# Cross-attention with softmax and residual, using Winograd-style block products

A Trainium2 kernel in Tile, and a series of changes to it. Each change is traced through the code, then its result is given.

The kernel treats eight batches one after another; `period(s, n, nn, nnn)` does the products of batch `s` while the scores, maxima and exponentials of batch `n` are woven in between. Scores lie in `n.e[h]` as four tiles of 2 x 128 keys by 512 queries; a column maximum `top[h]` is taken out, `Exp` is applied, and sums, reciprocals and `rden[h]` scale the results `s.y`. Block products are formed by a seven-product scheme, in which ScalarE copies seed PSUM banks, VectorE forms the sums, and some additions are accumulating DMAs. PSUM is split into four rotating banks of tag "s" and the single-slot tags "a0", "a1", "c0" and "c1"; most SBUF tags have one slot. Tile derives all semaphores from the traced order of reads and writes, so correctness rests on that order, on slot reuse and on how often each helper is called.

## The inputs

The reference program's inputs, by name, type and shape:

~~~text
x: float32 [8, 512, 1024]
ctx_2048: float32 [8, 512, 1024]
L0_xattn_Wq: float32 [64, 512]
L0_xattn_bq: float32 [64]
L0_xattn_Wk: float32 [64, 512]
L0_xattn_bk: float32 [64]
L0_xattn_Wv: float32 [512, 512]
L0_xattn_bv: float32 [512]
~~~

## The kernel

This version passes the check below. Parts that the changes do not touch are left out, as marked.

~~~python
from contextlib import ExitStack
import concourse.bass as bass
import concourse.tile as tile
from concourse import mybir
from concourse.bass import ts
from concourse.bass_isa import ReduceOp
from concourse._compat import with_exitstack
F32 = mybir.dt.float32
AF = mybir.ActivationFunctionType
ALU = mybir.AluOpType
@with_exitstack
def kernel_body(
    ctx: ExitStack,
    tc: tile.TileContext,
    x1: bass.AP,
    x2: bass.AP,
    x2T: bass.AP,
    x1h: bass.AP,
    x2h: bass.AP,
    wqk: bass.AP,
    wvT: bass.AP,
    out: bass.AP,
):
    nc = tc.nc
    P = 128
    B, C, N = x1.shape
    D = 64
    CT = C // P
    H = 512
    MH = N // P // 2
    WARM = 7
    lo, hi = slice(0, D), slice(D, 2 * D)
    const = ctx.enter_context(tc.tile_pool(name="const", bufs=1))
    sb = ctx.enter_context(tc.tile_pool(name="sb", bufs=1))
    dram = ctx.enter_context(
        tc.tile_pool(name="dram", bufs=2, space=bass.MemoryType.DRAM)
    )
    ps_s = ctx.enter_context(
        tc.tile_pool(name="ps_s", bufs=4, space=bass.MemoryType.PSUM)
    )
    ps_a = ctx.enter_context(
        tc.tile_pool(name="ps_a", bufs=1, space=bass.MemoryType.PSUM)
    )
    wqk_sb = const.tile([P, 2, wqk.shape[2]], F32, name="wqk_sb")
# ... lines 45 to 47 left out
    w = {
        k: const.tile([P, 2, C // 2], F32, name=f"w_{k}")
# ... lines 50 to 86 left out
    def load_x(s, x):
        s.x = sb.tile([P, CT, N], F32, tag="x", name=f"x_{s.b}_{x.tensor.name}")
        for c in range(CT):
            nc.sync.dma_start(s.x[:, c, :], x[s.b, ts(c, P), :])
    def load_a(s, *ks):
        for k in ks:
            s.a[k] = sb.tile(
                [P, MH, C // 2], F32, tag=f"a{k}", name=f"a{k}_{s.b}", bufs=1 + (k[0] == "2")
            )
            nc.sync.dma_start(s.a[k], x2T[s.b, int(k[0]) - 1, int(k[1]) - 1])
    def sum_a(s, *ks):
        for k in ks:
            if k != "S3":
                s.a[k] = sb.tile([P, MH, C // 2], F32, tag=f"a{k}", name=f"a{k}_{s.b}")
        left_sums(s.a, *ks)
    def copied_s4(s):
        s.a["S4"] = sb.tile([P, MH, C // 2], F32, tag="aS4", name=f"aS4_{s.b}")
        nc.scalar.mul(s.a["S4"], s.a["S2"], -1.0)
    def add_s4(s):
        nc.gpsimd.dma_start(s.a["S4"], x2T[s.b, 0, 1], accum_op=ALU.add)
    def begin_s1(s):
        s.a["S1"] = sb.tile([P, MH, C // 2], F32, tag="aS1", name=f"aS1_{s.b}")
        nc.scalar.mul(s.a["S1"], s.a["22"], -1.0)
    def end_s1(s):
        nc.gpsimd.dma_start(s.a["S1"], x2T[s.b, 1, 0], accum_op=ALU.add)
    def negate(s, k):
        if k == "S2":
            s.a[k] = sb.tile([P, MH, C // 2], F32, tag="aS2", name=f"aS2_{s.b}")
# ... lines 115 to 117 left out
    def add_11(s, k):
        nc.gpsimd.dma_start(s.a[k], x2T[s.b, 0, 0], accum_op=ALU.add)
    def project(s, nm, w_sb, bank=None):
        if bank:
            ps = ps_a.tile([P, H], F32, tag=bank, name=f"ps_{nm}_{s.b}")
        else:
            ps = ps_s.tile([P, H], F32, tag="s", name=f"ps_{nm}_{s.b}")
# ... lines 125 to 134 left out
    def queries(s, bank=None):
        ps = project(s, "q", wq_sb, bank)
        s.q = sb.tile([P, N], F32, tag="q", name=f"q_{s.b}", bufs=2)
# ... lines 138 to 146 left out
    def keys(s, bank=None):
        ps = project(s, "k", wk_sb, bank)
        s.k = sb.tile([P, H], F32, tag="k", name=f"k_{s.b}")
        nc.scalar.activation(s.k, ps, AF.Identity, bias=bk_sb)
    def scores(s, h, i, bank=None, parts=(slice(0, 512),)):
        if i == 0:
            s.e[h] = sb.tile([P, 2, MH, H], F32, tag=f"e{h}", name=f"e_{s.b}_{h}")
        e = s.e[h]
        name = f"{s.b}_{h}_{i}"
        ps = [
            ps_a.tile([P, H], F32, tag=f"{bank}{g}", name=f"ps_s{bank}{g}_{name}")
            if bank else ps_s.tile([P, H], F32, tag="s", name=f"ps_s{g}_{name}")
            for g in range(2)
        ]
        def score(n):
            for g, r in ((0, lo), (1, hi)):
                nc.tensor.matmul(
                    ps[g][:, n], s.k[r, ts(i, P)], s.q[r, ts(h, H)][:, n], start=True, stop=True
                )
        for n in parts:
            score(n)
        def copy(*halves):
            for g in halves or range(2):
                nc.scalar.copy(e[:, g, i, :], ps[g])
        copy.ps, copy.score = ps, score
        return copy
    def fold(s, h, i, kind, op):
        e = s.e[h]
        if i == 1:
            tag = "r" if (kind, s.b, h) == ("sum", 0, 0) else "fold"
            s.mx[h] = sb.tile([P, 2, H], F32, tag=tag, name=f"{kind}_{s.b}_{h}")
        f = s.mx[h]
        nc.vector.tensor_tensor(f, e[:, :, 0, :] if i == 1 else f, e[:, :, i, :], op)
# ... lines 180 to 183 left out
    def fold_halves(s, h, op):
        f = s.mx[h]
        nc.vector.tensor_tensor(f[:, 0, :], f[:, 0, :], f[:, 1, :], op)
    def highest(s, h, halves=True):
        if halves:
            fold_halves(s, h, ALU.max)
        s.top[h] = sb.tile([P, H], F32, tag="top", name=f"top_{s.b}_{h}", bufs=2)
        nc.gpsimd.partition_all_reduce(s.top[h], s.mx[h][:, 0, :], P, ReduceOp.max)
    def total(s, h):
        fold_halves(s, h, ALU.add)
        reduce_total(s, h)
    def total_0(s):
        s.mx[0] = f = sb.tile([P, 2, H], F32, tag="fold", name=f"sum_{s.b}_0")
# ... lines 197 to 199 left out
        s.den[0] = sb.tile([P, H], F32, tag="den", name=f"den_{s.b}_0", bufs=2)
        nc.gpsimd.partition_all_reduce(s.den[0], f[:, 0, :], P, ReduceOp.add)
        s.few[0] = sb.tile([D, 2, H // P], F32, tag="fews", name=f"fews_{s.b}", bufs=2)
# ... lines 203 to 205 left out
    def sum_1(s):
        t = s.t["T3"]
        s.mx[1] = sb.tile([P, 2, H], F32, tag="fold", name=f"sum_{s.b}_1")
        nc.vector.tensor_tensor(s.mx[1], t[:, 0:2, :], t[:, 2:4, :], ALU.add)
        fold_halves(s, 1, ALU.add)
    def total_1(s):
        sum_1(s)
        reduce_total(s, 1)
    def reduce_total(s, h):
        s.den[h] = sb.tile([P, H], F32, tag="den", name=f"den_{s.b}_{h}", bufs=2)
        nc.gpsimd.partition_all_reduce(s.den[h], s.mx[h][:, 0, :], P, ReduceOp.add)
        s.few[h] = sb.tile([P, H // P], F32, tag="few", name=f"few_{s.b}_{h}", bufs=2)
# ... lines 218 to 220 left out
    def invert(s, h):
        few = s.few[h]
        s.row[h] = row = dram.tile([1, H], F32, tag="row", name=f"row_{s.b}_{h}")
# ... lines 224 to 227 left out
        nc.vector.reciprocal(few, few)
        nc.gpsimd.dma_start(to, few)
    def spread(s, h):
        s.rden[h] = s.den[h]
        queue = nc.sync if s.b >= B - 2 else nc.gpsimd
        queue.dma_start(s.rden[h], s.row[h].broadcast_to([P, H]))
    def shares(s, h):
        invert(s, h)
        spread(s, h)
    def first_exponentials(s, g, i):
        e = s.e[0][:, g, i, :]
        nc.vector.tensor_tensor(e, e, s.top[0], ALU.subtract)
        nc.scalar.activation(e, e, AF.Exp)
    def lower(s, h, i, op=ALU.subtract):
        e = s.e[h][:, :, i, :]
        top = s.top[h].unsqueeze(1).to_broadcast([P, 2, H])
        nc.vector.tensor_tensor(e, e, top, op)
    def turn_top(s):
        nc.scalar.mul(s.top[0], s.top[0], -1.0)
    def lower_late(s):
        top = s.top[0].unsqueeze(1).to_broadcast([P, 2, H])
        nc.gpsimd.dma_start(s.e[0][:, :, 3, :], top, accum_op=ALU.add)
    def copy_22(s, j):
        if j == 0:
            s.y["22"] = sb.tile([P, 2, H], F32, tag="y22", name=f"y22_{s.b}")
        nc.scalar.copy(s.y["22"][:, j, :], s.bank["a", j])
    def lowers(s, h, of, to):
        for i in range(of, to):
            lower(s, h, i)
            yield
    def exponential(s, h, i):
        e = s.e[h][:, :, i, :]
        nc.scalar.activation(e, e, AF.Exp)
    def exponentials(s, h, i):
        lower(s, h, i)
        exponential(s, h, i)
    def right_sums(t, k):
# ... lines 265 to 271 left out
    def open_t(s):
        for n in ("T1", "T2"):
            s.t[n] = sb.tile([P, MH, H], F32, tag=f"e{n}", name=f"e{n}_{s.b}")
# ... lines 275 to 277 left out
    def copy_t4(s, parts=(0, 2)):
        if parts[0] == 0:
            s.t["T4"] = sb.tile([P, MH, H], F32, tag="eT4", name=f"eT4_{s.b}")
        t4 = s.t["T4"]
        for i in parts:
            nc.scalar.mul(t4[:, i : i + 2, :], s.t["21"][:, i : i + 2, :], -1.0)
    def add_t4(s):
        t4 = s.t["T4"]
        for i in (0, 2):
            nc.gpsimd.dma_start(t4[:, i : i + 2, :], s.t["T2"][:, i : i + 2, :], accum_op=ALU.add)
    def begin_t1(s, i):
        nc.scalar.mul(s.t["T1"][:, i : i + 2, :], s.t["22"][:, i : i + 2, :], -1.0)
    def end_t1(s):
        for i in (0, 2):
            nc.gpsimd.dma_start(
                s.t["T1"][:, i : i + 2, :], s.t["T2"][:, i : i + 2, :], accum_op=ALU.add
            )
    def sum_t3(s, i):
        t3 = s.t["T3"][:, i : i + 2, :]
        nc.gpsimd.dma_start(t3, s.t["22"][:, i : i + 2, :], accum_op=ALU.add)
    def copy_u6(s, j):
        if j == 0:
            s.tmp[6] = sb.tile([P, 2, H], F32, tag="u6", name=f"uy6_{s.b}")
        nc.scalar.copy(s.tmp[6][:, j, :], s.bank["a", j])
    def copy_u1(s, j):
        if j == 0:
            s.tmp[1] = sb.tile([P, 2, H], F32, tag="y22" if s.six or s.b == B - 1 else "yT1", name=f"uy1_{s.b}")
        nc.scalar.copy(s.tmp[1][:, j, :], s.bank["a", j])
    def sum_e(s, *ks):
        order = [(k, i) for i in (0, 2) for k in ks]
        for k, i in order if s.b == 0 else sorted(order):
            right_sums({n: v[:, i : i + 2, :] for n, v in s.t.items()}, k)
    def half_sums(s, part, *ks):
        for k in ks:
            right_sums({n: v[:, part, :] for n, v in s.t.items()}, k)
    def parts_6(s, k0):
# ... lines 314 to 322 left out
        s.tmp[6] = sb.tile([P, 2, H], F32, tag="u6", name=f"uy6_{s.b}")
# ... lines 324 to 327 left out
    def keys_parts(s):
        ps = ps_s.tile([P, H], F32, tag="s", name=f"ps_k_{s.b}")
        s.k = sb.tile([P, H], F32, tag="k", name=f"k_{s.b}")
# ... lines 331 to 339 left out
    def sum_y(s, k):
        y = s.y
        if k == "T2":
            for n in ("T1", "T2", "T4"):
                y[n] = sb.tile([P, 2, H], F32, tag=f"y{n}", name=f"y{n}_{s.b}")
            nc.vector.tensor_tensor(y["T2"], y["11"], y["T3"], ALU.add)
        else:
            nc.vector.tensor_tensor(y[k], y["22" if k == "T1" else "21"], y["T2"], ALU.subtract)
    def copy_yt4(s, *halves):
        for j in halves or (slice(0, 2),):
            nc.scalar.mul(s.y["T4"][:, j], s.y["T2"][:, j], -1.0)
    HALVES = left, right = slice(0, H // 2), slice(H // 2, H)
    MULT = {
# ... lines 353 to 360 left out
    def o_bank(s, bank):
        return {"a": "c", "c": "a"}[bank] if s.b == B - 1 else bank
    def multiply(s, stage, i, left, right, n_k, hook=None, rows=range(2)):
# ... lines 364 to 369 left out
        for j in rows:
            if opens:
                s.bank[bank, j] = ps_a.tile(
# ... lines 373 to 384 left out
            if i in (1, 6, 5):
                if j == 0:
                    s.tmp[i] = sb.tile([P, 2, H], F32, tag=f"u{i}", name=f"u{stage}{i}_{s.b}")
# ... lines 388 to 390 left out
    def multiply_o1(s):
        for j in range(2):
            s.bank["p", j] = ps = ps_s.tile([P, H], F32, tag="s", name=f"ps_o1{j}_{s.b}")
# ... lines 394 to 397 left out
            s.bank["a", j] = a = ps_a.tile([P, H], F32, tag=f"a{j}", name=f"ps_oa{j}_{s.b}_1")
            nc.scalar.copy(a, ps)
    LEFT = (
# ... lines 401 to 405 left out
    def weave(*streams):
        streams = list(streams)
        while streams:
            for stream in list(streams):
                if next(stream, "end") == "end":
                    streams.remove(stream)
# ... lines 412 to 415 left out
    def in_turn(*streams):
        for stream in streams:
            yield from stream
    LEFT_SUM = (
# ... lines 420 to 424 left out
    def left_stream(s, i, x, tag):
        v = {f"{p + 1}{q + 1}": x[:, ts(q, MH // 2), ts(p, P)] for p in range(2) for q in range(2)}
        sums = sb.tile([P, 4, MH // 2, P], F32, tag=tag, name=f"aI{i}_{s.b}")
        s.inner[i] = v
        for z, (k, x, y, op) in enumerate(LEFT_SUM if i in (1, 2) else LEFT):
            v[k] = sums[:, z]
            nc.vector.tensor_tensor(v[k], v[x], v[y], op)
            yield
    def inner_left(s, i, x, tag):
        weave(left_stream(s, i, x, tag))
    def right_stream(s, i, x, *tags):
        half = x.shape[1] // 2
        v = {f"{q + 1}{r + 1}": x[:, ts(q, half), ts(r, H // 2)] for q in range(2) for r in range(2)}
        last = 4 // len(tags)
        shape = [P, last, half, H // 2]
        sums = [
            sb.tile(shape, F32, tag=t, name=f"eI{i}{t}_{s.b}") if isinstance(t, str) else t for t in tags
        ]
        if i in (1, 2):
            for z, k in enumerate(("T1", "T2", "T4", "T3")):
                v[k] = sums[z // last][:, z % last]
            s.inner[i, "t"], s.inner[i, "m"] = v, sums[-1][:, last - 2 : last]
            sums_t = (
                ("T1", "12", "11", ALU.subtract),
                ("T3", "22", "12", ALU.add),
                ("T2", "T3", "11", ALU.subtract),
                ("T4", "21", "T2", ALU.subtract),
            )
            for k, x, y, op in sums_t if i == 1 else sums_t[1:3] + sums_t[:1] + sums_t[3:]:
                nc.vector.tensor_tensor(v[k], v[x], v[y], op)
                yield
            return
        both, t2, t4 = sums[0][:, 0:2], sums[-1][:, last - 2], sums[-1][:, last - 1]
        part = x.rearrange("p (q k) (r n) -> p q k r n", q=2, r=2)
        nc.vector.tensor_tensor(
            both, part[:, :, :, 1, :], part[:, 0].rearrange("p k r n -> p r k n"), ALU.subtract
        )
        s.inner[i, "t"] = v | {"T1": both[:, 0], "T3": both[:, 1], "T2": t2, "T4": t4}
        yield
        nc.vector.tensor_tensor(t2, both[:, 0], v["22"], ALU.subtract)
        yield
        nc.vector.tensor_tensor(t4, v["21"], t2, ALU.add)
        yield
    def inner_right(s, i, x, *tags):
        weave(right_stream(s, i, x, *tags))
    def inner_product(s, i, z, ps, opens, *copies):
# ... lines 471 to 483 left out
    def inner_parts(s, i):
        ks = ("third", "chain") if i in ((1, 6, 7) if s.six else (2, 7)) else ("chain", "third")
        of = {k: ps_s.tile([P, H], F32, tag="s", name=f"ps_i{i}{k}_{s.b}")[:, left] for k in ks}
        return of["chain"], of["third"]
    def left_values(i, k):
        x = w[k]
        inner_w[i] = v = {f"{p + 1}{q + 1}": x[:, q : q + 1, ts(p, P)] for p in range(2) for q in range(2)}
        sums = const.tile([P, 4, 1, P], F32, name=f"w_I{k}")
# ... lines 492 to 499 left out
    def multiply_573(s):
        s.inner["o7"], s.inner["o3"] = inner_w["o7"], inner_w["o3"]
        a = [ps_a.tile([P, H], F32, tag=f"a{j}", name=f"ps_oa{j}_{s.b}_7") for j in range(2)]
        chain, third = inner_parts(s, "o7")
        d = [ps_s.tile([P, H], F32, tag="s", name=f"ps_od{j}_{s.b}_3") for j in range(2)]
        for j in range(2):
            s.bank["a", j], s.bank["d", j] = a[j], d[j]
        v = sb.tile([P, H], F32, tag="top", name=f"vo73_{s.b}", bufs=2)
        v7, v3, copy = v[:, left], v[:, right], nc.scalar.copy
        u5 = s.tmp[5] = sb.tile([P, 2, H], F32, tag="u5", name=f"uo5_{s.b}")
# ... lines 510 to 530 left out
        for x in ORDER573:
# ... lines 532 to 546 left out
            elif x[0] == 4:
                part, k = divmod(x[1], 2)
                if x[1] == 2:
                    s.bank["last"] = last = ps_a.tile([P, H], F32, tag="c0", name="ps_last")
# ... lines 551 to 578 left out
    def join_o6(s):
        (a0, a1), m1 = (s.bank["a", 0], s.bank["a", 1]), s.m1
        nc.vector.tensor_tensor(a1, a1, m1[:, 1, :], ALU.add)
        nc.vector.tensor_tensor(a0, a0, m1[:, 0, :], ALU.add)
    def copy_o6(s):
        s.tmp[6] = sb.tile([P, 2, H], F32, tag="u6", name=f"uo6_{s.b}")
        for j in (1, 0):
            nc.scalar.copy(s.tmp[6][:, j, :], s.bank["a", j])
# ... lines 587 to 590 left out
    def multiply_all_573(s, hook):
        s.inner["o7"], s.inner["o3"] = inner_w["o7"], inner_w["o3"]
        (a0, a1), copy = (s.bank["a", 0], s.bank["a", 1]), nc.scalar.copy
        chain_3 = ps_s.tile([P, H], F32, tag="s", name=f"ps_io3chain_{s.b}")[:, left]
        v = sb.tile([P, H], F32, tag="top", name=f"vo73_{s.b}", bufs=2)
        v7, v3 = v[:, left], v[:, right]
        u3 = s.tmp[3] = sb.tile([P, 2, H], F32, tag="r", name=f"uo3_{s.b}")
# ... lines 598 to 603 left out
        c0, c1 = (ps_a.tile([P, H], F32, tag=f"c{j}", name=f"ps_oc{j}_{s.b}_7") for j in range(2))
        s.bank["c", 0], s.bank["c", 1] = c0, c1
        u5 = s.tmp[5] = sb.tile([P, 2, H], F32, tag="u5", name=f"uo5_{s.b}")
# ... lines 607 to 620 left out
        for i, z in ORDER_573:
# ... lines 622 to 632 left out
            hook((i, z))
        def complete(b1, v):
            b = b1.rearrange("p (a n) -> p a n", a=2)
            nc.vector.tensor_tensor(b, b, v.unsqueeze(1).to_broadcast([P, 2, H // 2]), ALU.add)
        s.complete = lambda: complete(c1, v7), lambda: complete(u3[:, 1, :], v3)
    def multiply_57(s, hook):
        s.inner["o7"] = inner_w["o7"]
        on, fresh = o_bank(s, "a"), o_bank(s, "c")
        bank = [ps_a.tile([P, H], F32, tag=f"{fresh}{j}", name=f"ps_o{fresh}{j}_{s.b}_7") for j in range(2)]
        s.bank[fresh, 0], s.bank[fresh, 1] = b0, b1 = bank
        chain, third = inner_parts(s, "o7")
        if s.one:
            v = sb.tile([P, H], F32, tag="top", name=f"vo7_{s.b}", bufs=2)[:, left]
        else:
            v = sb.tile([P, 2, H], F32, tag="aI3", name=f"vo7_{s.b}")[:, 0, left]
        s.tmp[5] = sb.tile([P, 2, H], F32, tag="u5", name=f"uo5_{s.b}")
# ... lines 649 to 681 left out
    def multiply_seeded(s, i, v_tag, hooks={}, bank=None):
        bank = bank or MULT[i][2]
        def fresh(j):
            s.bank[bank, j] = ps = ps_a.tile(
                [P, H], F32, tag=f"{bank}{j}", name=f"ps_y{bank}{j}_{s.b}_{i}"
            )
            return ps
        b0 = fresh(0)
        if s.six and i == 2:
            chain = ps_s.tile([P, H], F32, tag="s", name=f"ps_i{i}chain_{s.b}")[:, left]
            third = s.third
        else:
            chain, third = s.parts if s.six and i == 6 else inner_parts(s, i)
        if s.six and i == 1:
            s.third = third
            v = s.v1 = sb.tile([P, H // 2], F32, tag="v1", name=f"v1_{s.b}")
        elif v_tag == "top" or s.b == B - 1 and v_tag == "r":
            v = sb.tile([P, H], F32, tag="top", name=f"v{i}_{s.b}", bufs=2)[:, left]
        else:
            v = sb.tile([P, 2, H], F32, tag=v_tag, name=f"v{i}_{s.b}")[:, 0, left]
        seeded = s.six and i in (2, 6, 5)
        if seeded and i == 5:
            nc.scalar.copy(third, s.v6)
        def step(z, ps, opens, out=None, of=None):
            inner_product(s, i, z, ps, opens)
            if out is not None:
                nc.scalar.copy(out, of)
            if z in hooks:
                hooks[z]()
        step(1, chain, True, b0[:, left], chain)
        step(7, third, not seeded, v, third)
        if s.six and i == 6:
            s.v6 = v
        b1 = fresh(1)
        step(6, chain, False, b1[:, left], chain)
        step(2, b0[:, left], False)
        step(5, chain, False, b0[:, right], chain)
        step(4, b1[:, left], False, b1[:, right], chain)
        step(3, b0[:, right], False)
        def complete(b1=b1):
            b = b1.rearrange("p (a n) -> p a n", a=2)
            nc.vector.tensor_tensor(b, b, v.unsqueeze(1).to_broadcast([P, 2, H // 2]), ALU.add)
        return complete
    def begin_6(s):
        s.parts = inner_parts(s, 6)
        nc.scalar.copy(s.parts[1], s.v1)
    ORDER41 = (
        (4, 1), ("o1", 7), ("o1", 1), (4, 7), (4, 6), ("o1", 6), (4, 2),
        ("o1", 2), ("o1", 4), ("o1", 5), (4, 5), ("o1", 3), (4, 4), (4, 3),
    )
    ORDER41_6 = (
        (4, 1), (4, 7), (4, 6), (4, 2, 0), ("o1", 7), ("o1", 1), (4, 2, 1), (4, 5, 0),
        ("o1", 6), ("o1", 2), (4, 5, 1), ("o1", 4), ("o1", 5), (4, 4), ("o1", 3), (4, 3),
    )
    ORDER41_7 = (
        (4, 1), (4, 7), ("o1", 7), ("o1", 1), (4, 6), ("o1", 6), ("o1", 2),
        (4, 2), (4, 5), ("o1", 4), ("o1", 5), (4, 4), ("o1", 3), (4, 3),
    )
    ORDER41_3 = (
        *ORDER41[:-2], (4, 4), ("o6", 1), (4, 3), ("o6", 6), ("o6", 7), ("o6", 2), ("o6", 4), ("o6", 5),
    )
    def multiply_41(s, hook=None):
        s.inner["o1"] = inner_w["o1"]
        last = s.b == B - 1
        *inner, four0, four1 = (
            ps_s.tile([P, H], F32, tag="s", name=f"ps_i4{k}_{s.b}")
            for k in (() if last else ("third", "chain") if s.three else ("chain", "third")) + ("b0", "b1")
        )
        if s.three:
            inner.reverse()
            s.inner["o6"] = inner_w["o6"]
        to, grow = "ac" if last else "ca"
        c, a = (
            [ps_a.tile([P, H], F32, tag=f"{k}{j}", name=f"ps_o{k}{j}_{s.b}_1") for j in range(2)] for k in (to, grow)
# ... lines 756 to 759 left out
        if last:
            v = sb.tile([P, H], F32, tag="top", name=f"v41_{s.b}", bufs=2)
        else:
            v = sb.tile([P, 2, H], F32, tag="r", name=f"v41_{s.b}")[:, 0]
        v4, v1, copy = v[:, left], v[:, right], nc.scalar.copy
        c0, c1, f0, f1 = ([x[:, left], x[:, right]] for x in (*c, four0, four1))
        if last:
            chain = f0[1]
            steps = {
# ... lines 769 to 795 left out
        }
        def complete(b1, v):
            b = b1.rearrange("p (a n) -> p a n", a=2)
            nc.vector.tensor_tensor(b, b, v.unsqueeze(1).to_broadcast([P, 2, H // 2]), ALU.add)
# ... lines 800 to 805 left out
        for i, z, *ks in order:
            if (i, z) == ("o6", 1):
                chain_6 = ps_s.tile([P, H], F32, tag="s", name=f"ps_io6chain_{s.b}")[:, left]
# ... lines 809 to 813 left out
            elif (i, z) == ("o6", 7):
                s.third = third_6 = ps_s.tile([P, H], F32, tag="s", name=f"ps_io6third_{s.b}")[:, left]
                s.v6o = sb.tile([P, H // 2], F32, tag="aI3", name=f"vo6_{s.b}")
# ... lines 817 to 833 left out
            if (i, z) == ("o1", 3):
                complete(c[1], v1)
                if s.three:
                    s.m1 = sb.tile([P, 2, H], F32, tag="y11", name=f"uo1_{s.b}")
# ... lines 838 to 847 left out
    def join_67(s):
        nc.vector.tensor_tensor(s.tmp[6], s.tmp[6], s.tmp[7], ALU.add)
    def join_61(s):
        s.tmp[6] = sb.tile([P, 2, H], F32, tag="u6", name=f"uy6_{s.b}")
        for j in range(2):
            nc.vector.tensor_tensor(s.tmp[6][:, j, :], s.bank["a", j], s.tmp[1][:, j, :], ALU.add)
    def copy_7(s, j):
        if j == 0:
            s.tmp[7] = sb.tile([P, 2, H], F32, tag="u1", name=f"uy7_{s.b}")
        nc.scalar.mul(s.tmp[7][:, j, :], s.bank["c", j], -1.0)
    def evict_t3(s):
        s.y["T3"] = y = sb.tile([P, 2, H], F32, tag="y12", name=f"yT3_{s.b}")
        for j in range(2):
            nc.vector.tensor_tensor(
                y[:, j, :], s.tmp[7][:, j, :], s.bank["c", j], ALU.subtract
            )
    def scale_y(s, *ks):
        for k in ks:
            rden = s.rden[k in ("T3", "22")].unsqueeze(1).to_broadcast([P, 2, H])
            nc.vector.tensor_tensor(s.y[k], s.y[k], rden, ALU.mult)
    RESULT = {"11": ("c", 1), "22": ("c", 5), "12": ("a", None), "21": ("c", 6)}
    def evict_y(s, k):
        bank, add = RESULT[k]
        if k == "21" and s.one:
            bank = "four"
        if k == "22":
            bank, add = "a", 6
        s.y[k] = y = sb.tile([P, 2, H], F32, tag=f"y{k}", name=f"y{k}_{s.b}")
        for j in (1, 0) if bank == "four" and not s.three else range(2):
            if k == "21":
                nc.vector.tensor_tensor(y[:, j, :], s.tmp[add][:, j, :], s.bank[bank, j], ALU.subtract)
            else:
                nc.vector.tensor_tensor(y[:, j, :], s.bank[bank, j], s.tmp[add][:, j, :], ALU.add)
# ... lines 881 to 883 left out
    def add_x1(s, k):
        nc.gpsimd.dma_start(s.tmp[RESULT[k][1]], block(s, k, x1), accum_op=ALU.add)
# ... lines 886 to 889 left out
    def evict_o(s, k, hook=None, rows=range(2), between=None):
        bank, add = RESULT[k] if k != "11" else ("c" if s.one else "p", None)
        if k == "12" and s.three:
            add = 3
        if bank != "p":
            bank = o_bank(s, bank)
        if s.b == B - 1 and k == "12":
            bank = "d"
        r, h = int(k[0]) - 1, int(k[1]) - 1
        def bias(j):
            return bv_sb[2 * r + j]
        if s.b == B - 1:
            for j in rows:
                o = s.x[:, 2 * r + j, ts(h, H)]
                nc.vector.scalar_tensor_tensor(o, s.bank[bank, j], bias(j), o, ALU.add, ALU.add)
                nc.sync.dma_start(out[s.b, ts(2 * r + j, P), ts(h, H)], o)
            return
        if add is None:
            o = sb.tile([P, 2, H], F32, tag="u1" if k == "11" else "r", name=f"r{k}_{s.b}")
            for j in range(2):
                nc.scalar.activation(o[:, j, :], s.bank[bank, j], AF.Identity, bias=bias(j))
                if hook:
                    hook(j)
        else:
            u = s.tmp[add]
            o = sb.tile([P, 2, H], F32, tag="y12", name=f"o{k}_{s.b}") if k == "21" else u
            for j in range(2):
                nc.vector.scalar_tensor_tensor(
                    o[:, j, :], s.bank[bank, j], bias(j), u[:, j, :], ALU.add, ALU.add
                )
                if between and j == 0:
                    between()
        def leave():
            if k != "21":
                nc.gpsimd.dma_start(o, block(s, k, x1), accum_op=ALU.add)
            nc.sync.dma_start(block(s, k, out), o)
        if hook is None and k in ("12", "22"):
            return leave
        leave()
# ... lines 929 to 940 left out
    def add_tile(s, h, i):
        nc.gpsimd.dma_start(s.mx[h], s.e[h][:, :, i, :], accum_op=ALU.add)
    def copy_first(s, h):
        s.mx[h] = sb.tile([P, 2, H], F32, tag="eT2", name=f"sum_{s.b}_{h}")
        nc.scalar.copy(s.mx[h], s.e[h][:, :, 0, :])
# ... lines 946 to 949 left out
    def head_queries(s, x_sb, h, n, bank=None):
        if bank:
            ps = ps_a.tile([P, H], F32, tag=bank, name=f"ps_q_{s.b}_{h}")
        else:
            ps = ps_s.tile([P, H], F32, tag="s", name=f"ps_q_{s.b}_{h}")
# ... lines 955 to 963 left out
    def head_keys(s, n, bank):
        ps = ps_a.tile([P, H], F32, tag=bank, name=f"ps_k{bank}_{s.b}")
# ... lines 966 to 974 left out
    def head(s):
        s.q = sb.tile([P, N], F32, tag="q", name=f"q_{s.b}", bufs=2)
        s.k = sb.tile([P, H], F32, tag="k", name=f"k_{s.b}")
        x1_sb = sb.tile([P, CT, N], F32, tag="x", name="x1_head")
        x2_sb = sb.tile([P, 2, MH, H], F32, tag="e1", name="x2_head")
        s.x = x2_sb.rearrange("p t c (h n) -> p c t h n", h=2)
        nc.scalar.dma_start(wqk_sb[:, 0], wqk[0])
        warm = const.tile([P, P], F32, name="warm")
        nc.vector.memset(warm, 0.0)
        ps = ps_a.tile([P, H], F32, tag="a0", name="ps_warm")
# ... lines 985 to 1004 left out
        s.mx[0] = f = sb.tile([P, 2, H], F32, tag="fold", name=f"max_{s.b}_0")
# ... lines 1006 to 1027 left out
        s.a["S3"] = sb.tile([P, MH, C // 2], F32, tag="a21", name=f"aS3_{s.b}", bufs=2)
# ... lines 1029 to 1060 left out
    def nothing():
        pass
    def period(s, n, nn, nnn):
        late = s.b >= 1
        five = late and n is not None
        def first(i, rows=range(2)):
            multiply(s, "y", i, s.a, s.t, MH, rows=rows)
        def second(i):
            if i == 1:
                multiply_o1(s)
            else:
                multiply(s, "o", i, w, s.y, 2)
# ... lines 1073 to 1078 left out
        def next_keys():
            keys(nn)
            if nnn:
                load_x(nnn, x1)
# ... lines 1083 to 1188 left out
        else:
            complete_1 = multiply_seeded(s, 1, "y11", {
                4: lambda: copied_s4(s), 6: lambda: begin_t1(s, 2) if (s.six or s.lent) and s.b > 2 else None
            } if s.b > 1 else {2: lambda: exponential(s, 1, 3)})
            early = s.b > 1 and n is not None
            if not s.six:
                complete_1()
            sum_e(s, *(("T2 of T3",) if s.six or s.lent else ("T2",) if early else ("T1", "T2")))
            if s.six or s.lent:
                end_t1(s)
            sums_5 = (
                left_stream(s, 5, s.a["S1"], "i2"),
                right_stream(s, 5, s.t["T1"], *(("aI3", "y21") if s.six else ("yT1", "yT2") if s.lent else ("y21", "u1"))),
            )
            sums_7 = right_stream(s, 7, s.t["T3"], *(("y21", "u1") if s.lent else ("yT1", "yT2")))
            if s.lent:
                sums_5, sums_7 = (sums_5[0], sums_7), sums_5[1]
            if not early:
                sum_t3(s, 0)
                sum_t3(s, 2)
            if s.six:
                add_s4(s)
            if n:
                for leave in s.leave:
                    leave()
            if n and not early:
                invert(s, 0)
            if s.b > 1 and not s.six:
                add_s4(s)
            if s.six:
                weave(left_stream(s, 6, s.a["S2"], "i2"), right_stream(s, 6, s.t["T2"], "yT2", "y21"))
            else:
                if s.b == 1:
                    weave(sums_5[0], left_values("o1", "11"))
                if n and nn is None:
                    next(sums_5[1])
                    weave(sums_5[0])
                weave(*sums_5)
            if n is None:
                invert(s, 0)
                spread(s, 0)
                weave(left_stream(s, 7, s.a["S3"], "yT4"))
            complete_2 = multiply_seeded(
                s, 2, "yT1" if s.six else "y22" if n else "top", {
                    7: lambda: begin_6(s) if s.six else None, 5: lambda: copy_u1(s, 0), 4: lambda: copy_u1(s, 1)
                }
            )
            if n is None:
                copy_t4(s)
                add_t4(s)
                inner_left(s, 4, s.a["22"], "a12")
            if n is None:
                weave(sums_7)
            if s.b > 1:
                total_1(s)
            complete_2()
# ... lines 1245 to 1247 left out
            if s.six:
                copy_t4(s, (0,))
                multiply_seeded(s, 6, "top", {6: lambda: copy_t4(s, (2,))})
            else:
                if n:
# ... lines 1253 to 1255 left out
            if s.six:
                weave(left_stream(s, 7, s.a["S3"], "yT4"), sums_7)
            else:
                if n:
                    weave(left_stream(s, 7, s.a["S3"], "yT4"))
                if s.b == 1:
                    sum_a(s, "S4")
                    total_1(s)
            if n:
                if nn is None:
                    spread(s, 0)
                evict_q = scores_0(*(sums_5 if s.six else (sums_7,)))
                if nn:
                    spread(s, 0)
            if n is None:
                weave(left_stream(s, 3, s.a["S4"], "aI3"))
            if s.six:
                complete_7 = multiply_seeded(
                    s, 7, "y12", {6: evict_q} if nn else {}
                )
            else:
                complete_5 = multiply_seeded(s, 5, "top", {6: evict_q} if five and nn else {}, "a")
            if not s.six:
                complete_5()
            if n and s.b > 1 and not s.six:
                shares(s, 1)
            if n is None:
                for leave in s.leave:
                    leave()
            if n:
                sums_3 = right_stream(s, 3, s.t["22"], "eT2" if s.six else "eT1")
                if s.six:
                    if nn is None:
                        complete_7()
                    weave(left_stream(s, 3, s.a["S4"], "a12"))
                    if s.b > 1:
                        spread(s, 1)
                    else:
                        shares(s, 1)
                    if nn:
                        complete_7()
                    weave(sums_3)
                else:
                    next(sums_3)
                    if s.b == 1:
                        shares(s, 1)
                    weave(*([left_stream(s, 3, s.a["S4"], "aI3")] if nn else []), sums_3)
                if nn or not s.six:
                    lower(n, 0, 0)
            else:
                inner_right(s, 3, s.t["22"], "eT1")
                shares(s, 1)
            hooks = {}
            if s.six:
                if nn:
                    lower(n, 0, 1)
                complete_5 = multiply_seeded(s, 5, "yT4", {7: lambda: copy_7(s, 0), 6: lambda: copy_7(s, 1)}, "a")
                nc.gpsimd.dma_start(s.tmp[6], s.tmp[7], accum_op=ALU.add)
                complete_5()
                if nn is None:
                    lower(n, 0, 0)
                    lower(n, 0, 1)
                hooks |= {1: lambda: copy_22(s, 0), 7: lambda: copy_22(s, 1)}
            else:
                complete_7 = multiply_seeded(
                    s, 7, "y12", {} if n else {6: lambda: copy_22(s, 0), 4: lambda: copy_22(s, 1)}
                )
                complete_7()
                if n is None:
                    scale_y(s, "11")
                    inner_right(s, "o1", s.y["11"], "i2")
                copy_7(s, 0)
                if n:
                    hooks[7] = lambda: copy_7(s, 1)
                else:
                    copy_7(s, 1)
                    nc.gpsimd.dma_start(s.tmp[6], s.tmp[7], accum_op=ALU.add)
                    nc.gpsimd.dma_start(s.y["22"], s.tmp[6], accum_op=ALU.add)
            if n:
                hooks |= {6: lambda: exponential(n, 0, 0), 4: lambda: exponential(n, 0, 1)}
            if n and not s.six:
                lower(n, 0, 1)
            complete_3 = multiply_seeded(s, 3, "r", hooks, "c")
            if s.six:
                if nn:
                    lower(n, 0, 2)
                turn_top(n)
                nc.gpsimd.dma_start(s.y["22"], s.tmp[6], accum_op=ALU.add)
                lower_late(n)
            if n is None:
                right_4 = right_stream(s, 4, s.t["T4"], "eT2")
                next(right_4)
            if n and not s.six:
                join_67(s)
                evict_y(s, "22")
            if n is None:
                weave(right_4)
            if n:
                weave(left_stream(s, 4, s.a["22"], "aI3" if s.six else "a12"), right_stream(s, 4, s.t["T4"], "eT1" if s.six else "eT2"))
            if s.six and nn is None:
                complete_3()
                evict_t3(s)
            if s.six and s.b > 1:
                scale_y(s, "11")
                inner_right(s, "o1", s.y["11"], "i2")
            if not s.six or nn:
                complete_3()
                evict_t3(s)
        if n:
            if s.b:
                load_a(n, "11")
# ... lines 1367 to 1370 left out
            else:
                scores(n, 1, 0)()
                scores(n, 1, 1)()
                third = scores(n, 1, 3 if five else 2, "a")
                third(0)
                scores(n, 1, 2 if five else 3)()
                if not five:
                    third(1)
            if s.b == 0:
                exponential(n, 0, 0)
            if nn:
                if s.b:
                    begin_s1(n)
                    end_s1(n)
                next_keys()
        def late_score(x):
            if x == (4, 1):
                third(1)
                fold(n, 1, 3, "max", ALU.max)
        if five and nn is None:
            scale_y(s, "T3")
            fold(n, 1, 1, "max", ALU.max)
            sum_y(s, "T2")
            fold(n, 1, 2, "max", ALU.max)
        elif s.three:
            scale_y(s, "T3")
            fold(n, 1, 1, "max", ALU.max)
            sum_y(s, "T2")
            fold(n, 1, 2, "max", ALU.max)
            fold(n, 1, 3, "max", ALU.max)
            inner_right(s, "o6", s.y["T2"], sb.tile([P, 4, 1, H // 2], F32, tag="u5", name=f"eIo6_{s.b}"))
            both = sb.tile([P, 2, 4, 1, H // 2], F32, tag="eT2", name=f"eIo37_{s.b}")
            inner_right(s, "o7", s.y["T3"], both[:, 1])
            scale_y(s, "22")
        elif five:
            scale_y(s, "11")
            weave(
                right_stream(s, "o1", s.y["11"], "i2"),
                in_turn(singly(lambda: scale_y(s, "T3")), folds(n, 1, "max", ALU.max, 2)),
            )
            sum_y(s, "T2")
            fold(n, 1, 2, "max", ALU.max)
            scale_y(s, "22")
        else:
            if late:
                scale_y(s, "T3", *(("22",) if n else ()))
            sum_y(s, "T2")
            if n is None:
                scale_y(s, "22")
            if s.b == 0:
                sum_y(s, "T1")
        hooks = {}
        if s.b == 0:
            hooks = {6: lambda: exponential(n, 0, 1)}
        if five:
            if s.three:
                products = multiply_41(s, while_41)
                next(products)
                inner_right(s, "o3", s.y["22"], both[:, 0])
                highest(n, 1)
                next(products, None)
            else:
                products = multiply_41(s, None if nn else late_score)
                next(products)
                if nn:
                    highest(n, 1)
                sums_o7 = right_stream(s, "o7", s.y["T3"], "eT2" if s.six else "eT1")
                next(products, None)
                if nn:
                    copy_yt4(s)
            if nn is None:
                begin_s1(n)
                end_s1(n)
        elif late:
            weave(multiply_41(s))
        else:
            complete_4 = multiply_seeded(s, 4, "r", hooks)
            copy_first(n, 0)
            complete_4()
# ... lines 1450 to 1454 left out
            load_a(nn, "21", "22")
        evict_y(s, "21")
        scale_y(s, "21")
        if five and nn is None:
            highest(n, 1)
        if five and nn:
            nc.gpsimd.dma_start(s.y["T4"], s.y["21"], accum_op=ALU.add)
        if n is None:
            sum_y(s, "T1")
        if five:
            if not s.three:
                next(sums_o7)
            if nn is None:
                scale_y(s, "22")
            if s.three:
                products = multiply_all_573(s, while_573)
                next(products)
                join_o6(s)
                copy_o6(s)
            sum_y(s, "T1")
            if nn is None:
                lower(n, 0, 2, ALU.add)
            weave(
                in_turn(lowers(n, 0, MH if s.six else 2, MH), lowers(n, 1, 0, 2)),
                iter(()) if s.three else sums_o7,
            )
        if s.b == 0:
            add_tile(n, 0, 1)
            sum_y(s, "T4")
        if n is None:
            sum_y(s, "T4")
            inner_right(s, "o7", s.y["T3"], "eT1")
        if s.b == 0:
            second(1)
        if s.b == 0:
            exponentials(n, 0, 2)
            lower(n, 0, 3)
            add_tile(n, 0, 2)
            inner_right(s, "o7", s.y["T3"], "eT1")
            weave(folds(n, 1, "max", ALU.max))
            highest(n, 1)
            inner_left(n, 1, n.a["11"], "i2")
        if not s.three:
            second(6)
        if s.b == 0:
            exponential(n, 0, 3)
        if five and not s.six:
            exponential(n, 0, 2)
        if s.b == 0:
            negate(n, "S3")
        elif n:
            add_x1(s, "21")
        else:
            nc.gpsimd.dma_start(s.x[:, 2:4, 0:H], s.tmp[6], accum_op=ALU.add)
        second(2)
        evict_o(s, "11", while_11 if n else None)
        if s.six and nn is None:
            exponential(n, 0, 2)
        if s.b == 0:
            add_tile(n, 0, 3)
            add_x1(s, "21")
        if n:
            if five:
                sums_1 = left_stream(n, 1, n.a["11"], "i2")
                next(sums_1)
                weave(
                    sums_1,
                    singly(lambda: lower(n, 1, 2), lambda: lower(n, 1, 3) if nn else sum_y(s, "T4")),
                )
        if n is None:
            inner_right(s, "o3", s.y["22"], "eT2")
            multiply_573(s)
        elif s.three:
            weave(products)
            complete_7, complete_3 = s.complete
        elif late:
            complete_7 = multiply_57(s, while_57)
# ... lines 1532 to 1615 left out
_OUT = (8, 512, 1024)
def kernel(x, ctx_2048, L0_xattn_Wq, L0_xattn_bq, L0_xattn_Wk, L0_xattn_bk, L0_xattn_Wv, L0_xattn_bv):
# ... lines 1618 to 1637 left out
    for name, a in laid.items():
        a = _np.ascontiguousarray(a)
        arrays[f"in_{name}_dram"] = a
        args.append(nc.dram_tensor(f"in_{name}_dram", a.shape, mybir.dt.from_np(a.dtype), kind="ExternalInput").ap())
    args.append(nc.dram_tensor("out_0_dram", _OUT, F32, kind="ExternalOutput").ap())
# ... lines 1643 to 1647 left out
~~~

## The check

Each version is built for the chip and then run in the instruction-level simulator with its race detector on. The run must end, and the outputs must be finite and agree with the reference within bounds. A version can fail by a data race (a PSUM bank conflict among them), a semaphore race, a deadlock, NaN or inf, wrong values, a read of memory that it has not written, or a refusal by the build. The simulator fills memory that was never written with NaN and refuses most reads of bytes that still belong to an earlier tile. Tile gives a tile its slot at its first write; tiles of one tag take their slots in the order in which the code first writes them, while other ready work may be reordered; a deadlock over slots is found when the kernel is built.

## Change 1, to the kernel above

~~~diff
--- before.py
+++ after.py
@@ -1386,12 +1386,12 @@
         def late_score(x):
             if x == (4, 1):
                 third(1)
-                fold(n, 1, 3, "max", ALU.max)
         if five and nn is None:
             scale_y(s, "T3")
             fold(n, 1, 1, "max", ALU.max)
             sum_y(s, "T2")
             fold(n, 1, 2, "max", ALU.max)
+            lower(n, 0, 2, ALU.add)
         elif s.three:
             scale_y(s, "T3")
             fold(n, 1, 1, "max", ALU.max)
@@ -1438,6 +1438,8 @@
                 next(products, None)
                 if nn:
                     copy_yt4(s)
+                if s.six:
+                    exponential(n, 0, 2)
             if nn is None:
                 begin_s1(n)
                 end_s1(n)
@@ -1456,6 +1458,7 @@
         evict_y(s, "21")
         scale_y(s, "21")
         if five and nn is None:
+            fold(n, 1, 3, "max", ALU.max)
             highest(n, 1)
         if five and nn:
             nc.gpsimd.dma_start(s.y["T4"], s.y["21"], accum_op=ALU.add)
~~~

The change adds an earlier `lower(n, 0, 2, ALU.add)` and an `exponential(n, 0, 2)` under `s.six`, and moves the last max fold from `late_score` to just before `highest(n, 1)`. Two things are to be checked: whether tile 2 of `n.e[0]` is lowered once and exponentiated once in each period, and whether the fold of tile 3 follows its copy by `third(1)` and precedes `highest(n, 1)`.

With `nn` None, `s.b` is 6 and `n` is batch 7. `s.six` holds there, since the kernel's own late `lower(n, 0, 2, ALU.add)` needs the sign that `turn_top(n)` sets under `s.six`. `turn_top(n)` leaves -m in `n.top[0]`. The new `lower(n, 0, 2, ALU.add)` makes tile 2 equal to x - m, and the new `exponential(n, 0, 2)` makes it p = exp(x - m).

The diff keeps two older lines. After `sum_y(s, "T1")`, `if nn is None:` runs `lower(n, 0, 2, ALU.add)` and gives p - m. After `evict_o(s, "11", ...)`, `if s.six and nn is None:` runs `exponential(n, 0, 2)` and gives exp(p - m). That is two lowerings and two exponentials.

`late_score` still calls `third(1)`; the fold stands behind both `next` calls on `products` and directly ahead of `highest(n, 1)`, so that place holds. Tile 2 carries 256 of the 1024 keys, so the first 512 output columns of batch 7 are weighted wrongly.

Verdict: it gives wrong values.

Result: the version gave wrong values.

~~~text
output 0 (8, 512, 1024): relative error 2.301e-02 (under 2e-2 is asked for); farthest at (7, 455, 463): 0.036100298166275024 for -1.7287496328353882
~~~

## Change 2, to the kernel above

~~~diff
--- before.py
+++ after.py
@@ -1237,8 +1237,6 @@
                 copy_t4(s)
                 add_t4(s)
                 inner_left(s, 4, s.a["22"], "a12")
-            if n is None:
-                weave(sums_7)
             if s.b > 1:
                 total_1(s)
             complete_2()
@@ -1268,7 +1266,7 @@
                 if nn:
                     spread(s, 0)
             if n is None:
-                weave(left_stream(s, 3, s.a["S4"], "aI3"))
+                weave(sums_7, left_stream(s, 3, s.a["S4"], "aI3"))
             if s.six:
                 complete_7 = multiply_seeded(
                     s, 7, "y12", {6: evict_q} if nn else {}
@@ -1277,7 +1275,7 @@
                 complete_5 = multiply_seeded(s, 5, "top", {6: evict_q} if five and nn else {}, "a")
             if not s.six:
                 complete_5()
-            if n and s.b > 1 and not s.six:
+            if s.b > 1 and not s.six:
                 shares(s, 1)
             if n is None:
                 for leave in s.leave:
~~~

The change delays the last batch's `sums_7` so that it is woven with left stream 3, and lets `shares(s, 1)` after `complete_5` run for that batch too. Two things are to be checked: whether the operands and slots of `sums_7` are valid at its new place, and whether `s.few[1]` is inverted and `s.rden[1]` spread exactly once for the last batch.

`sums_7` is a generator, so its tiles are made when `weave` first advances it. The accumulations `sum_t3(s, 0)` and `sum_t3(s, 2)` are traced above both places. In the last batch `copy_u1` uses tag "y22" and product 2 keeps its value in "top", so neither takes "yT1" or "yT2". The new place is still ahead of `multiply_seeded(s, 5, ...)` and `multiply_seeded(s, 7, ...)`. This place holds.

For the last batch `s.b` is 7 and `s.six` is false, since `turn_top(n)` under `s.six` needs an `n`. The widened test therefore runs `shares(s, 1)` after `complete_5()`. The `else` branch behind `inner_right(s, 3, s.t["22"], "eT1")` still runs `shares(s, 1)` as well.

`invert` does `nc.vector.reciprocal(few, few)` in place. The first call turns the sum d into 1/d, and the second turns 1/d back into d. The second `spread` then overwrites `s.rden[1]` with d. `scale_y` multiplies "T3" and "22" by d, so the attention term in columns 512 to 1023 of batch 7 is too large by d squared.

Verdict: it gives wrong values.

Result: the version gave wrong values.

~~~text
output 0 (8, 512, 1024): relative error 1.300e+01 (under 2e-2 is asked for); farthest at (7, 13, 885): 2253.35498046875 for -0.05972397327423096
~~~

## Change 3, to the kernel above

~~~diff
--- before.py
+++ after.py
@@ -1352,15 +1352,11 @@
                 weave(right_4)
             if n:
                 weave(left_stream(s, 4, s.a["22"], "aI3" if s.six else "a12"), right_stream(s, 4, s.t["T4"], "eT1" if s.six else "eT2"))
-            if s.six and nn is None:
-                complete_3()
-                evict_t3(s)
             if s.six and s.b > 1:
                 scale_y(s, "11")
                 inner_right(s, "o1", s.y["11"], "i2")
-            if not s.six or nn:
-                complete_3()
-                evict_t3(s)
+            complete_3()
+            evict_t3(s)
         if n:
             if s.b:
                 load_a(n, "11")
@@ -1386,12 +1382,12 @@
         def late_score(x):
             if x == (4, 1):
                 third(1)
-                fold(n, 1, 3, "max", ALU.max)
         if five and nn is None:
             scale_y(s, "T3")
             fold(n, 1, 1, "max", ALU.max)
             sum_y(s, "T2")
             fold(n, 1, 2, "max", ALU.max)
+            lower(n, 0, 2, ALU.add)
         elif s.three:
             scale_y(s, "T3")
             fold(n, 1, 1, "max", ALU.max)
@@ -1438,6 +1434,8 @@
                 next(products, None)
                 if nn:
                     copy_yt4(s)
+                if s.six:
+                    exponential(n, 0, 2)
             if nn is None:
                 begin_s1(n)
                 end_s1(n)
@@ -1456,6 +1454,7 @@
         evict_y(s, "21")
         scale_y(s, "21")
         if five and nn is None:
+            fold(n, 1, 3, "max", ALU.max)
             highest(n, 1)
         if five and nn:
             nc.gpsimd.dma_start(s.y["T4"], s.y["21"], accum_op=ALU.add)
@@ -1472,8 +1471,6 @@
                 join_o6(s)
                 copy_o6(s)
             sum_y(s, "T1")
-            if nn is None:
-                lower(n, 0, 2, ALU.add)
             weave(
                 in_turn(lowers(n, 0, MH if s.six else 2, MH), lowers(n, 1, 0, 2)),
                 iter(()) if s.three else sums_o7,
@@ -1508,8 +1505,6 @@
             nc.gpsimd.dma_start(s.x[:, 2:4, 0:H], s.tmp[6], accum_op=ALU.add)
         second(2)
         evict_o(s, "11", while_11 if n else None)
-        if s.six and nn is None:
-            exponential(n, 0, 2)
         if s.b == 0:
             add_tile(n, 0, 3)
             add_x1(s, "21")
~~~

The change issues `complete_3` and `evict_t3` behind the `s.six` block of "o1" right sums in every case, moves tile 2's lowering and exponential earlier, and moves the last max fold next to `highest(n, 1)`. Two things are to be checked: whether tile 2 of `n.e[0]` gets one lowering followed by one exponential in each period, and whether the slots of `evict_t3` and `inner_right` can be granted in the new order.

Under `s.six` with an `nn`, `lower(n, 0, 2)` subtracts before `turn_top(n)`. With `nn` None that call is skipped, and `lower(n, 0, 2, ALU.add)` adds the turned maximum later; the former late call is deleted. `lowers(n, 0, MH if s.six else 2, MH)` is empty for `s.six` and covers tile 2 otherwise. The new `exponential(n, 0, 2)` stands under `s.six` behind the lowering; another one stands under `five and not s.six`. The new one sits in the `else` of `if s.three:`, which `s.six` with an `nn` cannot reach, since without `s.three` the `elif five:` branch would scale "11" a second time. At `s.b` 6 tile 2 gets one lowering, then one `Exp`.

Only `s.six` with `nn` None sees a new order of `complete_3`. `inner_right(s, "o1", s.y["11"], "i2")` needs "i2", whose left sums were last read by product 5, traced earlier. `evict_t3` needs "y12", whose value `complete_7()` read ahead of product 3. `scale_y(s, "11")` and the "o1" sums touch neither bank "c" nor `s.tmp[7]`, so neither group needs the other's data.

The last fold follows both `next(products)` calls and stands directly ahead of `highest(n, 1)`, so the maximum is complete.

Verdict: it passes the check.

Result: the version passed the check.

## Change 4, to the kernel above

~~~diff
--- before.py
+++ after.py
@@ -1508,8 +1508,6 @@
             nc.gpsimd.dma_start(s.x[:, 2:4, 0:H], s.tmp[6], accum_op=ALU.add)
         second(2)
         evict_o(s, "11", while_11 if n else None)
-        if s.six and nn is None:
-            exponential(n, 0, 2)
         if s.b == 0:
             add_tile(n, 0, 3)
             add_x1(s, "21")
~~~

The change removes the `exponential(n, 0, 2)` that followed `evict_o(s, "11", ...)` when `s.six` holds and `nn` is None. Two things are to be checked: whether another call applies `Exp` to tile 2 of `n.e[0]` in that period after its lowering, and whether the sums and products that read this tile in the next period receive exponentials.

In the period with `nn` None, `turn_top(n)` leaves -m in `n.top[0]`, and `lower(n, 0, 2, ALU.add)` makes tile 2 of `n.e[0]` equal to x - m. The next printed call, `if five and not s.six: exponential(n, 0, 2)`, is skipped because `s.six` holds. `exponentials(n, 0, 2)` belongs to `s.b == 0`. The kernel before the diff is correct with the removed line in it; any further `Exp` on this tile would have made its result exp(exp(x - m)). The removed call was thus the only one.

Tile 2 spans 2 x 128 of the 1024 keys for the 512 queries of half 0. These 256 rows enter the block sums, the products and the denominators of batch 7 as x - m. Such a number is zero or negative, where a weight exp(x - m) between 0 and 1 belongs.

Numerator and denominator both take the raw differences, so the error does not cancel. The first 512 output columns of batch 7 come out wrong, though finite and without any race.

Verdict: it gives wrong values.

Result: the version gave wrong values.

~~~text
output 0 (8, 512, 1024): relative error 1.142e-01 (under 2e-2 is asked for); farthest at (7, 52, 318): 1.1232961416244507 for 4.429584503173828
~~~

## Change 5, on top of change 3

~~~diff
--- before.py
+++ after.py
@@ -1352,11 +1352,15 @@
                 weave(right_4)
             if n:
                 weave(left_stream(s, 4, s.a["22"], "aI3" if s.six else "a12"), right_stream(s, 4, s.t["T4"], "eT1" if s.six else "eT2"))
+            if s.six and nn is None:
+                complete_3()
+                evict_t3(s)
             if s.six and s.b > 1:
                 scale_y(s, "11")
                 inner_right(s, "o1", s.y["11"], "i2")
-            complete_3()
-            evict_t3(s)
+            if not s.six or nn:
+                complete_3()
+                evict_t3(s)
         if n:
             if s.b:
                 load_a(n, "11")
~~~

The change puts `complete_3` and `evict_t3` back ahead of `scale_y(s, "11")` and the "o1" right sums when `s.six` holds and `nn` is None. Two things are to be checked: whether `complete_3` and `evict_t3` run exactly once, in that order, in every case, and whether the "y12" slot is free of `complete_7`'s value when `evict_t3` first writes it.

The first pair stands under `if s.six and nn is None`, the second under `if not s.six or nn`. The second condition is the negation of the first, so exactly one pair runs in each period of this branch. In both pairs `complete_3()` comes first: it adds product 3's held value into the second "c" bank, and `evict_t3` then subtracts that bank from `s.tmp[7]`.

`multiply_seeded(s, 7, "y12", ...)` keeps its value in the single "y12" slot, and `complete_7()` is the only reader. Without `s.six` it is called directly after product 7; with `s.six` it is called before or after the left sums of product 3, by `nn`. Every one of these calls is traced ahead of `multiply_seeded(s, 3, "r", hooks, "c")`, so for the "y12" slot the first write of `evict_t3` waits only for accesses that precede it in the code.

`scale_y(s, "11")` and the "o1" sums now follow the first pair. They read `s.y["11"]` and `s.rden[0]` and write "i2", none of which the pair touches, and `scale_y(s, "T3")` still comes after the eviction.

Verdict: it passes the check.

Result: the version passed the check.

## Change 6, on top of change 3

~~~diff
--- before.py
+++ after.py
@@ -238,10 +238,10 @@
         e = s.e[0][:, g, i, :]
         nc.vector.tensor_tensor(e, e, s.top[0], ALU.subtract)
         nc.scalar.activation(e, e, AF.Exp)
-    def lower(s, h, i, op=ALU.subtract):
+    def lower(s, h, i):
         e = s.e[h][:, :, i, :]
         top = s.top[h].unsqueeze(1).to_broadcast([P, 2, H])
-        nc.vector.tensor_tensor(e, e, top, op)
+        nc.vector.tensor_tensor(e, e, top, ALU.subtract)
     def turn_top(s):
         nc.scalar.mul(s.top[0], s.top[0], -1.0)
     def lower_late(s):
@@ -301,7 +301,7 @@
         nc.scalar.copy(s.tmp[6][:, j, :], s.bank["a", j])
     def copy_u1(s, j):
         if j == 0:
-            s.tmp[1] = sb.tile([P, 2, H], F32, tag="y22" if s.six or s.b == B - 1 else "yT1", name=f"uy1_{s.b}")
+            s.tmp[1] = sb.tile([P, 2, H], F32, tag="y22" if s.six else "yT1", name=f"uy1_{s.b}")
         nc.scalar.copy(s.tmp[1][:, j, :], s.bank["a", j])
     def sum_e(s, *ks):
         order = [(k, i) for i in (0, 2) for k in ks]
@@ -1205,7 +1205,11 @@
                 sums_5, sums_7 = (sums_5[0], sums_7), sums_5[1]
             if not early:
                 sum_t3(s, 0)
-                sum_t3(s, 2)
+                if n:
+                    sum_t3(s, 2)
+                else:
+                    t3 = s.t["T3"][:, 2:4, :]
+                    nc.vector.tensor_tensor(t3, t3, s.t["22"][:, 2:4, :], ALU.add)
             if s.six:
                 add_s4(s)
             if n:
@@ -1229,7 +1233,7 @@
                 spread(s, 0)
                 weave(left_stream(s, 7, s.a["S3"], "yT4"))
             complete_2 = multiply_seeded(
-                s, 2, "yT1" if s.six else "y22" if n else "top", {
+                s, 2, "yT1" if s.six else "y22", {
                     7: lambda: begin_6(s) if s.six else None, 5: lambda: copy_u1(s, 0), 4: lambda: copy_u1(s, 1)
                 }
             )
@@ -1237,8 +1241,6 @@
                 copy_t4(s)
                 add_t4(s)
                 inner_left(s, 4, s.a["22"], "a12")
-            if n is None:
-                weave(sums_7)
             if s.b > 1:
                 total_1(s)
             complete_2()
@@ -1268,7 +1270,7 @@
                 if nn:
                     spread(s, 0)
             if n is None:
-                weave(left_stream(s, 3, s.a["S4"], "aI3"))
+                weave(sums_7, left_stream(s, 3, s.a["S4"], "aI3"))
             if s.six:
                 complete_7 = multiply_seeded(
                     s, 7, "y12", {6: evict_q} if nn else {}
@@ -1277,7 +1279,7 @@
                 complete_5 = multiply_seeded(s, 5, "top", {6: evict_q} if five and nn else {}, "a")
             if not s.six:
                 complete_5()
-            if n and s.b > 1 and not s.six:
+            if s.b > 1 and not s.six:
                 shares(s, 1)
             if n is None:
                 for leave in s.leave:
@@ -1304,7 +1306,6 @@
                     lower(n, 0, 0)
             else:
                 inner_right(s, 3, s.t["22"], "eT1")
-                shares(s, 1)
             hooks = {}
             if s.six:
                 if nn:
@@ -1317,35 +1318,27 @@
                     lower(n, 0, 1)
                 hooks |= {1: lambda: copy_22(s, 0), 7: lambda: copy_22(s, 1)}
             else:
-                complete_7 = multiply_seeded(
-                    s, 7, "y12", {} if n else {6: lambda: copy_22(s, 0), 4: lambda: copy_22(s, 1)}
-                )
+                complete_7 = multiply_seeded(s, 7, "y12")
                 complete_7()
-                if n is None:
-                    scale_y(s, "11")
-                    inner_right(s, "o1", s.y["11"], "i2")
+                hooks[7] = lambda: copy_7(s, 1)
                 copy_7(s, 0)
-                if n:
-                    hooks[7] = lambda: copy_7(s, 1)
-                else:
-                    copy_7(s, 1)
-                    nc.gpsimd.dma_start(s.tmp[6], s.tmp[7], accum_op=ALU.add)
-                    nc.gpsimd.dma_start(s.y["22"], s.tmp[6], accum_op=ALU.add)
             if n:
                 hooks |= {6: lambda: exponential(n, 0, 0), 4: lambda: exponential(n, 0, 1)}
             if n and not s.six:
                 lower(n, 0, 1)
             complete_3 = multiply_seeded(s, 3, "r", hooks, "c")
             if s.six:
-                if nn:
-                    lower(n, 0, 2)
+                lower(n, 0, 2)
                 turn_top(n)
                 nc.gpsimd.dma_start(s.y["22"], s.tmp[6], accum_op=ALU.add)
                 lower_late(n)
             if n is None:
+                scale_y(s, "11")
+                inner_right(s, "o1", s.y["11"], "i2")
+            if n is None:
                 right_4 = right_stream(s, 4, s.t["T4"], "eT2")
                 next(right_4)
-            if n and not s.six:
+            if not s.six:
                 join_67(s)
                 evict_y(s, "22")
             if n is None:
@@ -1367,11 +1360,10 @@
             else:
                 scores(n, 1, 0)()
                 scores(n, 1, 1)()
-                third = scores(n, 1, 3 if five else 2, "a")
+                third = scores(n, 1, 2, "a")
                 third(0)
-                scores(n, 1, 2 if five else 3)()
-                if not five:
-                    third(1)
+                scores(n, 1, 3)()
+                third(1)
             if s.b == 0:
                 exponential(n, 0, 0)
             if nn:
@@ -1382,12 +1374,12 @@
         def late_score(x):
             if x == (4, 1):
                 third(1)
+                fold(n, 1, 3, "max", ALU.max)
         if five and nn is None:
             scale_y(s, "T3")
             fold(n, 1, 1, "max", ALU.max)
             sum_y(s, "T2")
             fold(n, 1, 2, "max", ALU.max)
-            lower(n, 0, 2, ALU.add)
         elif s.three:
             scale_y(s, "T3")
             fold(n, 1, 1, "max", ALU.max)
@@ -1426,10 +1418,10 @@
                 highest(n, 1)
                 next(products, None)
             else:
-                products = multiply_41(s, None if nn else late_score)
+                fold(n, 1, 3, "max", ALU.max)
+                products = multiply_41(s)
                 next(products)
-                if nn:
-                    highest(n, 1)
+                highest(n, 1)
                 sums_o7 = right_stream(s, "o7", s.y["T3"], "eT2" if s.six else "eT1")
                 next(products, None)
                 if nn:
@@ -1453,9 +1445,6 @@
             load_a(nn, "21", "22")
         evict_y(s, "21")
         scale_y(s, "21")
-        if five and nn is None:
-            fold(n, 1, 3, "max", ALU.max)
-            highest(n, 1)
         if five and nn:
             nc.gpsimd.dma_start(s.y["T4"], s.y["21"], accum_op=ALU.add)
         if n is None:
~~~

The change lowers tile 2 before `turn_top`, finishes the half-1 scores and folds before `multiply_41`, and reorders the last batch's sums, shares, evictions and tags. Two things are to be checked: whether tile 2 of `n.e[0]` is lowered once, with `s.top[0]` in the sign that subtraction needs, and whether `s.tmp[1]` in "yT1" has been read for the last time before `sums_7` needs that slot.

Under `s.six`, `lower(n, 0, 2)` now stands above `turn_top(n)` without a test on `nn`. `n.top[0]` still holds +m, so tile 2 becomes x - m. The call with `ALU.add` is deleted, and `lowers(n, 0, MH if s.six else 2, MH)` runs from 4 to 4. `lower_late(n)` adds the turned maximum to tile 3 only. Tile 2 is lowered once, with the right sign.

In the last batch `copy_u1(s, 0)` first writes `s.tmp[1]` into the one "yT1" slot during product 2. Its printed readers are `evict_y(s, "11")` and `join_61`. From `weave(sums_7, ...)` down to `scale_y(s, "11")` and `join_67(s)` this path is printed whole and calls neither, yet these two lines need `s.y["11"]` and `s.tmp[6]`. Both were therefore made above the weave, and the slot comes free without anything from `sums_7`.

Product 2's value in "y22" is read by `complete_2()` before `evict_y(s, "22")` writes that tag. `shares(s, 1)` runs once, after `complete_5()`. At step 7 of product 3, `copy_7(s, 1)` reads the second "c" bank ahead of `fresh(1)`, and `join_67(s)` with `evict_y(s, "22")` forms the same sum as the deleted copies and DMAs. `third(1)` and the folds of half 1 stand ahead of `highest(n, 1)`; a repeated max fold would change nothing.

Verdict: it passes the check.

Result: the version passed the check.

## Change 7, on top of change 6

~~~diff
--- before.py
+++ after.py
@@ -1205,11 +1205,7 @@
                 sums_5, sums_7 = (sums_5[0], sums_7), sums_5[1]
             if not early:
                 sum_t3(s, 0)
-                if n:
-                    sum_t3(s, 2)
-                else:
-                    t3 = s.t["T3"][:, 2:4, :]
-                    nc.vector.tensor_tensor(t3, t3, s.t["22"][:, 2:4, :], ALU.add)
+                sum_t3(s, 2)
             if s.six:
                 add_s4(s)
             if n:
@@ -1233,7 +1229,7 @@
                 spread(s, 0)
                 weave(left_stream(s, 7, s.a["S3"], "yT4"))
             complete_2 = multiply_seeded(
-                s, 2, "yT1" if s.six else "y22", {
+                s, 2, "yT1" if s.six else "y22" if n else "top", {
                     7: lambda: begin_6(s) if s.six else None, 5: lambda: copy_u1(s, 0), 4: lambda: copy_u1(s, 1)
                 }
             )
@@ -1371,10 +1367,6 @@
                     begin_s1(n)
                     end_s1(n)
                 next_keys()
-        def late_score(x):
-            if x == (4, 1):
-                third(1)
-                fold(n, 1, 3, "max", ALU.max)
         if five and nn is None:
             scale_y(s, "T3")
             fold(n, 1, 1, "max", ALU.max)
@@ -1401,10 +1393,8 @@
             scale_y(s, "22")
         else:
             if late:
-                scale_y(s, "T3", *(("22",) if n else ()))
+                scale_y(s, "T3", "22")
             sum_y(s, "T2")
-            if n is None:
-                scale_y(s, "22")
             if s.b == 0:
                 sum_y(s, "T1")
         hooks = {}
~~~

The change returns the last batch's second `T3` sum to an accumulating DMA and its `multiply_seeded` 2 value to the "top" tag, removes `late_score`, and merges two `scale_y` calls. Two things are to be checked: whether the "top" slots can be granted in the order of their first writes, and whether both halves of `s.t["T3"]` are complete before `total_1` and `sums_7` read them.

Tag "top" has `bufs=2`. In the last batch `multiply_seeded(s, 2, ...)` first writes its value at step 7, and `complete_2()` is its only reader. Product 5 writes its own "top" value in a call traced after `complete_2()`, and `complete_5()` reads it. Product 3's "r" becomes "top" for `s.b == B - 1`, after that. Each reader precedes the next first write, so these three need one slot in turn; `s.top[0]` had its last read in `lower_late(n)` one period earlier, and `s.top[1]` can hold at most the other slot.

With `n` None, `early` is false, so `sum_t3(s, 0)` and `sum_t3(s, 2)` both run. They accumulate into the disjoint ranges 0:2 and 2:4. The Trainium skill's page "DMA: Bandwidth & Descriptors" says the full semaphore increment means the data has landed; Tile makes the later VectorE reads in `total_1` and `sums_7` wait for it. Both halves are complete.

`products = multiply_41(s)` passes no hook, so `late_score` has no caller. The merged `scale_y` finds `s.y["22"]` already evicted, and `shares(s, 1)` already traced.

Verdict: it passes the check.

Result: the version passed the check.

## Change 8, on top of change 5

~~~diff
--- before.py
+++ after.py
@@ -1305,6 +1305,7 @@
             else:
                 inner_right(s, 3, s.t["22"], "eT1")
                 shares(s, 1)
+                scale_y(s, "11")
             hooks = {}
             if s.six:
                 if nn:
~~~

The change adds a `scale_y(s, "11")` directly after `shares(s, 1)` in the branch that the last batch takes. Two things are to be checked: whether `s.y["11"]` is already evicted and `s.rden[0]` already spread at that point, and whether `s.y["11"]` is multiplied by `s.rden[0]` exactly once before `inner_right(s, "o1", ...)` reads it.

For `n` None, `invert(s, 0)` and `spread(s, 0)` are traced ahead of the left sums of product 7, so `s.rden[0]` holds 1/d well before the new line. From the new line down to the existing `scale_y(s, "11")` every statement on the last batch's path is printed, and none evicts "11". `s.y["11"]` is thus already final at the new line, and this place holds: the new multiply reads valid operands and gives numerator / d.

`s.six` is false in the last batch, so the next branch runs `multiply_seeded(s, 7, "y12", ...)` and `complete_7()`. Then `if n is None:` calls `scale_y(s, "11")` again. `scale_y` works in place, `nc.vector.tensor_tensor(s.y[k], s.y[k], rden, ALU.mult)`, so `s.y["11"]` becomes numerator / d squared.

`inner_right(s, "o1", s.y["11"], "i2")` reads this twice-scaled block, and `sum_y(s, "T2")` adds it to `y["T3"]`. No slot or semaphore is violated, but block "11" is short by a factor d for each query, and batch 7's output is wrong.

Verdict: it gives wrong values.

Result: the version gave wrong values.

~~~text
output 0 (8, 512, 1024): relative error 5.141e-02 (under 2e-2 is asked for); farthest at (7, 204, 197): -1.6424330472946167 for -3.0128889083862305
~~~
